# A change to a kernel

A Trainium2 kernel in raw Bass. Each change is traced through the code before it is run; then its result is given, and at the end why.

## The inputs

The reference program's inputs, by name, type and shape:

~~~text
L0_attn_hidden_states: float32 [4, 512, 512]
L0_attn_q_weight: float32 [512, 512]
L0_attn_q_scale: float32 [512]
L0_attn_k_weight: float32 [128, 512]
L0_attn_k_scale: float32 [128]
L0_attn_v_weight: float32 [128, 512]
L0_attn_v_scale: float32 [128]
L0_attn_o_weight: float32 [512, 512]
L0_attn_o_scale: float32 [512]
L0_ffn_w1: float32 [1792, 512]
L0_ffn_mean_w1: float32 [1792, 512]
L0_ffn_w2: float32 [512, 1792]
L0_ffn_mean_w2: float32 [512, 1792]
L0_ffn_w3: float32 [1792, 512]
L0_ffn_mean_w3: float32 [1792, 512]
~~~

## The kernel

This version passes the check below. Parts that the changes do not touch are left out, as marked.

~~~python
import numpy as np
import concourse.bass as bass
from concourse import mybir
from contextlib import ExitStack
FP32 = mybir.dt.float32
FP32R = mybir.dt.float32r
BF16 = mybir.dt.bfloat16
I32 = mybir.dt.int32
ALU = mybir.AluOpType
ACT = mybir.ActivationFunctionType
AX = mybir.AxisListType
P = 128
BATCH, SEQ, HID = 4, 512, 512
HEADS, KV_HEADS = 32, 8
HEAD_DIM = HID // HEADS
REP = HEADS // KV_HEADS
GROUPS = BATCH * KV_HEADS
INTER = 1792
KT = HID // P
TT = SEQ // P
NT = BATCH * TT
IT = INTER // P
QT, KTILE, VTILE, OT = 0, 4, 5, 6
WTILES = 10
BIT_IN = 768
EPS = 1e-5
FLT_MAX = float(np.finfo(np.float32).max)
GUARD = 1e6
SHIFT_MAX = 3e38
STACK = 96
SHIFT_ROW = 64
def positive(eng, sem, value):
    if not isinstance(value, int) or value > 0:
        eng.wait_ge(sem, value)
def settle(eng):
    eng.nop(nofuse=True)
Y_RING = 4
RING = 4
class Chain:
    def __init__(self, eng, sem):
        self.eng, self.sem, self.base, self.k, self.saved = eng, sem, 0, 0, 0
    def link(self, ins):
        ins.then_inc(self.sem, 1)
        self.k += 1
        self.eng.wait_ge(self.sem, self.base + self.k)
    def enter(self, i, per):
        self.saved, self.per = self.base + self.k, per
        self.base, self.k = self.saved + i * per, 0
    def leave(self, times):
        assert self.k == self.per, (self.k, self.per)
        self.base, self.k = self.saved + times * self.per, 0
def decoder_layer(nc, x, q_w, q_s, k_w, k_s, v_w, v_s, o_w, o_s, w1, m1, w2, m2, w3, m3, out):
    ctx = ExitStack()
    def sem(name):
        return ctx.enter_context(nc.semaphore(name))
    def sems(name, n):
        return [sem(f"{name}{i}") for i in range(n)]
    def region(scope):
        return lambda name, shape, dt=FP32: scope.enter_context(nc.sbuf_tensor(name, shape, dt))
    q_dram = nc.dram_tensor("q_parts", [GROUPS, 2, HEAD_DIM, REP, SEQ], FP32, kind="Internal").ap()
    k_dram = nc.dram_tensor("k_stack", [GROUPS, 4 * HEAD_DIM, SEQ], FP32, kind="Internal").ap()
    fac_dram = nc.dram_tensor("factors", [2, WTILES, P], FP32, kind="Internal").ap()
    u_dram = nc.dram_tensor("weighted_values", [BATCH, KT, 2 * REP, 2 * HEAD_DIM, SEQ], FP32, kind="Internal").ap()
    rec_dram = nc.dram_tensor("reciprocals", [BATCH, HEADS, SEQ], FP32, kind="Internal").ap()
    x1_dram = nc.dram_tensor("residual", [NT, P, HID], FP32, kind="Internal").ap()
# ... lines 66 to 79 left out
    v_sb = mid("v_sb", [P, GROUPS, TT, HEAD_DIM])
    with ExitStack() as scope:
        sb = region(scope)
        x_sb = sb("x_sb", [P, NT, HID])
        w_sgn = sb("w_sgn", [P, WTILES, HID], BF16)
        w_nat = sb("w_nat", [P, WTILES, HID])
        signs = sb("signs_qkv", [P, KT, BIT_IN], FP32R)
        scl = sb("scl", [P, WTILES])
        wstat = sb("wstat", [P, 6, WTILES])
        stats = sb("stats", [P, NT, 6])
        mv = sb("mv", [P, NT, 2])
        ve = sb("ve", [P, NT])
        rstd = sb("rstd", [P, NT])
        xn = [sb(f"xn{p}", [P, TT, HID]) for p in range(2)]
        xh = [sb(f"xh{p}", [P, KT, SEQ], FP32R) for p in range(2)]
        xl = [sb(f"xl{p}", [P, KT, SEQ], FP32R) for p in range(2)]
        yq = [w_nat[:, n, :] for n in range(Y_RING)]
        q_hi = sb("q_hi", [P, 5, SEQ], FP32R)
        q_lo = sb("q_lo", [P, 5, SEQ], FP32R)
        g_mask = [sb(f"g_mask{p}", [P, SEQ], I32) for p in range(2)]
        g_alt = [sb(f"g_alt{p}", [P, SEQ]) for p in range(2)]
    with ExitStack() as scope:
        sb = region(scope)
        q_slot = [sb(f"q_slot{s}", [STACK, REP, SEQ], FP32R) for s in range(4)]
        k_slot = [sb(f"k_slot{s}", [STACK, SEQ], FP32R) for s in range(4)]
        v_slot = [sb(f"v_slot{s}", [P, TT, 32]) for s in range(2)]
        nmx = [sb(f"nmx{s}", [P, REP * TT]) for s in range(2)]
        shift = [sb(f"shift{s}", [REP * TT, 2, P], FP32R) for s in range(2)]
        probs = [sb(f"probs{s}", [P, REP, SEQ]) for s in range(2)]
        u_sb = [sb(f"u_sb{s}", [P, SEQ]) for s in range(2)]
    until_c.close()
    late = region(ctx)
    wh = [late(f"wh{p}", [P, 2, HID], FP32R) for p in range(2)]
    wl = [late(f"wl{p}", [P, 2, HID], FP32R) for p in range(2)]
    dh = [late(f"dh{p}", [P, HID], FP32R) for p in range(2)]
    dl = [late(f"dl{p}", [P, HID], FP32R) for p in range(2)]
    w1T = late("w1T", [P, IT, HID])
    w3T = late("w3T", [P, IT, HID])
    w2T = late("w2T", [P, IT, HID])
    fxh = late("fxh", [P, KT, SEQ], FP32R)
    fxl = late("fxl", [P, KT, SEQ], FP32R)
    an = late("an", [P, TT, HID])
    ah = late("ah", [P, KT, SEQ], FP32R)
    al = late("al", [P, KT, SEQ], FP32R)
    x1 = late("x1", [P, TT, HID])
    oy = late("oy", [P, SEQ])
    o_mask = late("o_mask", [P, SEQ], I32)
    o_alt = late("o_alt", [P, SEQ])
    sums = late("sums", [P, P])
    st2 = late("st2", [P, TT, 6])
    mv2 = late("mv2", [P, TT, 2])
    ve2 = late("ve2", [P, TT])
    rstd2 = late("rstd2", [P, TT])
    with ExitStack() as scope:
        sb = region(scope)
        wn += [sb(f"wn{p}", [P, 3, HID]) for p in range(2, RING)]
        mn += [sb(f"mn{p}", [P, 3, HID]) for p in range(2, RING)]
    with ExitStack() as scope:
        sb = region(scope)
        gate = sb("gate", [P, SEQ])
        hh = [sb(f"hh{p}", [P, SEQ], FP32R) for p in range(2)]
        hl = [sb(f"hl{p}", [P, SEQ], FP32R) for p in range(2)]
        res = sb("res", [P, TT, HID])
    psum = ctx.enter_context(nc.psum_tensor("psum", [P, 8, 512], FP32))
    BANK = [psum[:, i, :] for i in range(8)]
    x_in = sems("x_in", BATCH)
    w_in = sems("w_in", 3)
    scl_in = sem("scl_in")
    const_ok = sem("const_ok")
    wstat_ok = sem("wstat_ok")
    sgn_ok = sem("sgn_ok")
    sgnT_ok = sem("sgnT_ok")
    signs_ok = sem("signs_ok")
    fac_out = sem("fac_out")
    fac_in = sem("fac_in")
    stat_ch = sem("stat_ch")
    rstd_ok = sem("rstd_ok")
    dve_ch = sem("dve_ch")
    xn_ok = sems("xn_ok", 2)
    xT_ok = sems("xT_ok", 2)
    xh_ok = sems("xh_ok", 2)
    xl_ok = sems("xl_ok", 2)
    q_mm = sem("q_mm")
    yq_ok = sem("yq_ok")
    yg_ok = sem("yg_ok")
    qh_ok = sem("qh_ok")
    ql_ok = sem("ql_ok")
    part_out = sems("part_out", 5)
    vT_mm = sem("vT_mm")
    v_ok = sem("v_ok")
    first_in = sems("first_in", 3)
    slot_in = sems("slot_in", 4)
    cleared = sem("cleared")
    slot_init = sem("slot_init")
    vs_ok = sem("vs_ok")
    s_mm = sem("s_mm")
    s_max = sem("s_max")
    mT_ok = sem("mT_ok")
    sh_hi = sem("sh_hi")
    sh_lo = sem("sh_lo")
    shift_in = sems("shift_in", 4)
    t_mm = sem("t_mm")
    exp_ok = sem("exp_ok")
    pv_mm = sem("pv_mm")
    u_ok = sem("u_ok")
    u_out = sems("u_out", 2)
    fw_in = sems("fw_in", 2)
    fd_ok = sem("fd_ok")
    fsum_ok = sem("fsum_ok")
    sums_in = sem("sums_in")
    rec_out = sem("rec_out")
    an_in = sem("an_in")
    x_again = sem("x_again")
    rec_ok = sem("rec_ok")
    aT_ok = sem("aT_ok")
    ah_ok = sem("ah_ok")
    al_ok = sem("al_ok")
    o_mm = sem("o_mm")
    oy_ok = sem("oy_ok")
    x1_ok = sem("x1_ok")
    x1_out = sem("x1_out")
    c_ch = sem("c_ch")
    ve2_ok = sem("ve2_ok")
    rstd2_ok = sem("rstd2_ok")
    xn2_ok = sem("xn2_ok")
    x2T_mm = sem("x2T_mm")
    fxh_ok = sem("fxh_ok")
    fxl_ok = sem("fxl_ok")
    dtot_ok = sem("dtot_ok")
    ctot_mm = sem("ctot_mm")
    coeff_ok = sem("coeff_ok")
    wn_in = sems("wn_in", RING)
    d_ok = sem("d_ok")
    sg_ok = sem("sg_ok")
    w_ok = sem("w_ok")
    wT_mm = sem("wT_mm")
    wT_ok = sem("wT_ok")
    wh_ok = sem("wh_ok")
    wl_ok = sem("wl_ok")
    dh_ok = sem("dh_ok")
    dl_ok = sem("dl_ok")
    g_mm = sem("g_mm")
    u_mm = sem("u_mm")
    silu_ok = sem("silu_ok")
    h_ok = sem("h_ok")
    hh_ok = sem("hh_ok")
    hl_ok = sem("hl_ok")
    d_mm = sem("d_mm")
    res_in = sem("res_in")
    res_ok = sem("res_ok")
    out_done = sem("out_done")
    WEIGHT_SETS = ((QT, 4), (KTILE, 2), (OT, 4))
    LAST_G = GROUPS - 1
    GATE, UP, DOWN = 0, 1, 2
    NORM_STEP = KT + TT
    LAG = 4
    MT = KTILE + 2
    CREDIT = 4
    S_AHEAD = 14
    S_USES = GROUPS * 8
    SUMS_STEP = (0, 3)
    ATTENDED_STEP = (2, 2)
    SPLIT_STEP = (2, 3)
    PROJECT_STEPS = [(3, 0), (3, 1), (3, 2), (3, 3)]
    NORM_TILES = (5, 6)
    MEAN_BANK = 0
    def att_bank(b, n):
        return n if isinstance(b, int) else 6 + n % 2
    def norm_bank(b, n):
        return (6, 7, 6, 7)[n] if isinstance(b, int) else (6, 7, GATE, UP)[n]
    block = ctx.enter_context(nc.Block())
    def load_group(eng, g, s, done):
        for copy in range(2):
            eng.dma_start(q_slot[s][32 * copy:32 * copy + 32].bitcast(FP32),
                         q_dram[bass.ds(g, 1)].rearrange("o l d j t -> (o l d) j t")
                         ).then_inc(done, 16)
        eng.dma_start(k_slot[s][0:SHIFT_ROW].bitcast(FP32),
                     k_dram[bass.ds(g, 1)].rearrange("o r t -> (o r) t")).then_inc(done, 16)
    @block.sync
    def _(sp):
# ... lines 260 to 264 left out
        for s in range(3):
            sp.nop(nofuse=True).then_inc(slot_in[s], 48)
        sp.wait_ge(wstat_ok, 5)
        sp.dma_start(fac_dram.rearrange("a w p -> p a w"), wstat[:, 3:5, :],
                     allow_slow_non_contiguous=True).then_inc(fac_out, 16)
        sp.wait_ge(fac_out, 16)
        sp.dma_start(fac_row[:].rearrange("p a t c -> p a (t c)"),
                     fac_dram[:, OT:].rearrange("a w p -> a (w p)").unsqueeze(0).to_broadcast([P, 2, KT * P])
                     ).then_inc(fac_in, 16)
        with sp.Fori(0, 2) as i:
            for p in range(2):
                b = 2 * i + p
# ... lines 277 to 290 left out
        def load_shift(g, s):
            for part, ready in enumerate((sh_hi, sh_lo)):
                sp.wait_ge(ready, g + 1)
                sp.dma_start(q_slot[s][SHIFT_ROW + part:SHIFT_ROW + part + 1].bitcast(FP32).rearrange("o j (t c) -> o (j t) c", c=P),
                             shift[s % 2][:, part, :].bitcast(FP32)).then_inc(shift_in[s], 16)
        def store_values(g, s):
            sp.wait_ge(u_ok, g + 1)
            sp.dma_start(u_dram.rearrange("b k r c t -> (b k r c) t")[bass.ds(P * g, P)], u_sb[s % 2][:]
                         ).then_inc(u_out[s % 2], 16)
# ... lines 300 to 304 left out
        def load_tile(e, w_dst, m_dst, done):
            for k, (w, m) in enumerate(((w1, m1), (w3, m3))):
                sp.dma_start(w_dst[:, k, :], w[bass.ds(e * P, P), :]).then_inc(done, 16)
                sp.dma_start(m_dst[:, k, :], m[bass.ds(e * P, P), :]).then_inc(done, 16)
            for w, dst in ((w2, w_dst), (m2, m_dst)):
                sp.dma_start(dst[:, 2, :].rearrange("p (t c) -> p t c", c=P),
                             w[:, bass.ds(e * P, P)].rearrange("(t p) c -> p t c", p=P)).then_inc(done, 16)
        def load_sums(b):
            settle(sp)
            for k in range(KT):
                sp.dma_start(sums[2 * REP * TT * k:2 * REP * TT * (k + 1)],
                             u_dram[bass.ds(b, 1), k, :, HEAD_DIM, :].rearrange("o r (q t) -> (o r) q t", q=TT)
                             ).then_inc(sums_in, 16)
        def load_batch(b):
# ... lines 319 to 322 left out
            sp.wait_ge(rec_ok, b + 1)
            settle(sp)
            sp.dma_start(rec_dram[bass.ds(b, 1)].rearrange("o h (q t) -> (o h q) t", q=TT), sums[:]).then_inc(rec_out, 16)
            sp.wait_ge(rec_out, 16 * (b + 1))
            settle(sp)
            for kt in range(KT):
                heads = rec_dram[bass.ds(b, 1), 2 * REP * kt:2 * REP * (kt + 1), :].rearrange("o h t -> (o h) t")
                sp.dma_start(al[:, kt, :].bitcast(FP32), heads.unsqueeze(1).to_broadcast([2 * REP, HEAD_DIM, SEQ])
                             ).then_inc(an_in, 16)
        def sp_steps(i, first=False, last=False):
            for s in range(4):
                g = 4 * i + s
                if s % 2 == 0 and not last:
                    h = s // 2
                    if not first:
                        sp.wait_ge(fsum_ok, 3 * (2 * i + h - 1))
                        settle(sp)
                    load_tile(2 * i + h, wn[h], mn[h], fw_in[h])
                if not (last and s > 0):
                    positive(sp, t_mm, 16 * g)
                    load_group(sp, g + 3, (s + 3) % 4, slot_in[(s + 3) % 4])
                if not (last and s == 3):
                    load_shift(g + 1, (s + 1) % 4)
                if last and s == 0:
                    for p in range(2):
                        sp.wait_ge(u_out[p], 16 * KV_HEADS // 2)
                    load_sums(0)
                if last and s == 1:
                    load_batch(0)
                if last and s >= 2:
                    if s == 2:
                        sp.wait_ge(fsum_ok, 3 * IT)
                    for e in range(2 * (s - 2), 2 * (s - 1)):
                        load_tile(e, wn[e], mn[e], wn_in[e])
                if not (first and s == 0):
                    store_values(g - 1, s + 3)
        sp_steps(0, first=True)
        with sp.Fori(1, GROUPS // 4 - 1) as i:
            sp_steps(i)
        sp_steps(GROUPS // 4 - 1, last=True)
        store_values(LAST_G, 3)
        def store_residual(b):
            sp.wait_ge(x1_ok, 4 * (b + 1))
            settle(sp)
            sp.dma_start(x1_dram[bass.ds(4 * b, 4)].rearrange("t p c -> p t c"), x1[:]).then_inc(x1_out, 16)
        for e in range(RING, IT):
            sp.wait_ge(wT_mm, 3 * (e - RING + 1))
            load_tile(e, wn[e % RING], mn[e % RING], wn_in[e % RING])
        store_residual(0)
        for p in range(2):
            sp.wait_ge(u_out[p], 16 * GROUPS // 2)
        def finish_batch(b):
            settle(sp)
            sp.wait_ge(x1_out, 16 * (b + 1))
            settle(sp)
            sp.dma_start(res[:], x1_dram[bass.ds(4 * b, TT)].rearrange("t p c -> p t c")).then_inc(res_in, 16)
            for t in range(TT):
                sp.wait_ge(res_ok, CREDIT + 4 * b + t + 1)
                settle(sp)
                sp.dma_start(out[bass.ds(b, 1), t * P:(t + 1) * P, :].rearrange("o p c -> (o p) c"),
                             res[:, t, :]).then_inc(out_done, 16)
        sp.wait_ge(wT_mm, 3 * IT)
        with sp.Fori(0, BATCH - 1) as b:
            load_sums(b + 1)
            sp.wait_ge(x2T_mm, 4 * (b + 1))
            settle(sp)
            sp.wait_ge(x1_out, 16 * (b + 1))
            settle(sp)
            sp.wait_ge(xn2_ok, 4 * (b + 1))
            settle(sp)
            sp.wait_ge(o_mm, 4 * (b + 1))
            settle(sp)
            load_batch(b + 1)
            store_residual(b + 1)
            finish_batch(b)
            sp.wait_ge(out_done, 64 * (b + 1))
            settle(sp)
        finish_batch(BATCH - 1)
        sp.wait_ge(out_done, 64 * BATCH)
    @block.gpsimd
    def _(pool):
        nc.gpsimd.memset(ident[:], 0.0).then_inc(const_ok, 1)
        pool.wait_ge(const_ok, 1)
        nc.gpsimd.affine_select(out=ident[:], in_=ident[:], compare_op=ALU.not_equal, fill=1.0, base=0,
                                pattern=[[-1, P]], channel_multiplier=1).then_inc(const_ok, 1)
        pool.wait_ge(const_ok, 2)
        nc.gpsimd.tensor_copy(ident16[:], ident[:]).then_inc(const_ok, 1)
        nc.gpsimd.memset(half[:], -0.5).then_inc(const_ok, 1)
        nc.gpsimd.memset(ones[:], 1.0).then_inc(const_ok, 1)
        pool.wait_ge(const_ok, 5)
        pool.wait_ge(stat_ch, 2 * NT + 1)
        nc.gpsimd.tensor_tensor(rstd[:], ve[:], half[:], ALU.pow).then_inc(rstd_ok, 1)
        for p in range(2):
            pool.wait_ge(xn_ok[p], 8)
        for s in range(4):
            nc.gpsimd.memset(q_slot[s][SHIFT_ROW:STACK].bitcast(FP32), 0.0).then_inc(slot_init, 1)
        for m in range(5):
            pool.wait_ge(part_out[m], 2 * 64)
        for g in range(3):
            load_group(nc.gpsimd, g, g, first_in[g])
        def clear_shift(g, s):
            settle(pool)
            nc.gpsimd.memset(q_slot[s][SHIFT_ROW:SHIFT_ROW + 2].bitcast(FP32), 0.0).then_inc(cleared, 1)
        def fill_values(g, s):
            settle(pool)
            nc.gpsimd.tensor_copy(v_slot[s][:, :, 0:HEAD_DIM],
                                  v_sb[:, bass.ds(g, 1), :, :].rearrange("p o t d -> p (o t) d")).then_inc(vs_ok, 1)
        pool.wait_ge(slot_init, 14)
        pool.wait_ge(v_ok, BATCH)
        fill_values(0, 0)
        fill_values(1, 1)
        def pool_steps(i, first=False, last=False):
            for s in range(4):
                g = 4 * i + s
                if s % 2 == 1 and not last:
                    h = s // 2
                    pool.wait_ge(vs_ok, g + 1)
                    settle(pool)
                    pool.wait_ge(fw_in[h], 96 * (i + 1))
                    nc.gpsimd.tensor_tensor(wn[h][:], wn[h][:], mn[h][:], ALU.subtract).then_inc(fd_ok, 1)
                    pool.wait_ge(fd_ok, 2 * i + h + 1)
                if not (first and s == 0):
                    if not (last and s > 0):
                        pool.wait_ge(t_mm, 16 * g)
                        pool.wait_ge(vs_ok, g + 1)
                        clear_shift(g + 3, (s + 3) % 4)
                    if not (last and s == 3):
                        pool.wait_ge(pv_mm, 4 * g)
                        if not (last and s > 0):
                            pool.wait_ge(cleared, g)
                        fill_values(g + 1, (s + 1) % 2)
        pool_steps(0, first=True)
        with pool.Fori(1, GROUPS // 4 - 1) as i:
            pool_steps(i)
        pool_steps(GROUPS // 4 - 1, last=True)
        def norm_factor(b):
            pool.wait_ge(ve2_ok, b + 1)
            nc.gpsimd.tensor_tensor(rstd2[:], ve2[:], half[:, 0:TT], ALU.pow).then_inc(rstd2_ok, 1)
        for e in range(IT):
            pool.wait_ge(wn_in[e % RING], 96 * (e // RING + 1))
            nc.gpsimd.tensor_tensor(wn[e % RING][:], wn[e % RING][:], mn[e % RING][:], ALU.subtract).then_inc(d_ok, 1)
            if e == RING - 1:
                norm_factor(0)
        def split_down(b, e, src, parity):
            n = IT * b + e
            pool.wait_ge(d_mm, CREDIT + n - 1)
            settle(pool)
            nc.gpsimd.tensor_copy(dh[parity][:], w2T[:, bass.ds(src, 1), :].rearrange("p o c -> p (o c)")
                                  ).then_inc(dh_ok, 1)
        pool.wait_ge(wT_ok, 3 * IT)
        with pool.Fori(0, BATCH - 1) as b:
            for e in range(LAG + NORM_STEP + 1):
                split_down(b, e, e, e % 2)
            norm_factor(b + 1)
            for e in range(LAG + NORM_STEP + 1, IT):
                split_down(b, e, e, e % 2)
        with pool.Fori(0, IT // 2) as i:
            for p in range(2):
                split_down(BATCH - 1, 2 * i + p, 2 * i + p, p)
    @block.scalar
    def _(act):
        act.nop(nofuse=True).then_inc(silu_ok, CREDIT)
        act.nop(nofuse=True).then_inc(yq_ok, CREDIT)
        def load_weight(src, t0, tiles, done):
            act.dma_start(w_nat[:, t0:t0 + tiles, :], src.rearrange("(t p) c -> p t c", p=P)).then_inc(done, 16)
        load_weight(q_w, QT, 4, w_in[0])
        load_weight(k_w, KTILE, 1, w_in[1])
        load_weight(v_w, VTILE, 1, w_in[1])
        load_weight(o_w, OT, 4, w_in[2])
        for src, t0, tiles in ((q_s, QT, 4), (k_s, KTILE, 1), (v_s, VTILE, 1), (o_s, OT, 4)):
            act.dma_start(scl[:, t0:t0 + tiles], src.rearrange("(t p) -> p t", p=P),
                          allow_slow_non_contiguous=True).then_inc(scl_in, 16)
        for n, (t0, tiles) in enumerate(WEIGHT_SETS):
            act.wait_ge(wstat_ok, n + 1)
            for m in range(t0, t0 + tiles):
                nc.scalar.activation(w_sgn[:, m, :], w_nat[:, m, :], ACT.Sign,
                                     scale=wstat[:, 2, m:m + 1]).then_inc(sgn_ok, 1)
            for m in range(t0, t0 + tiles):
                act.wait_ge(sgnT_ok, m + 1)
                dst = signs[:, :, m * P:(m + 1) * P] if m < OT else signs_o[:, :, (m - OT) * P:(m - OT + 1) * P]
                src = BANK[m % 4].bitcast(BF16)[:, 0:HID].rearrange("p (t c) -> p t c", c=P)
                nc.scalar.activation(dst, src, ACT.Copy).then_inc(signs_ok, 1)
        act.wait_ge(wstat_ok, 5)
        def scale_tile(b, m, slot):
            n = MT * b + m
            act.wait_ge(q_mm, n + 1)
            act.wait_ge(yg_ok, CREDIT + n + 1 - Y_RING)
            nc.scalar.activation(yq[slot], BANK[4 + m % 3], ACT.Copy, scale=wstat[:, 3, m:m + 1]).then_inc(yq_ok, 1)
        def hi_tile(b, m):
            act.wait_ge(yg_ok, CREDIT + MT * b + m + 1)
            act.wait_ge(part_out[m], 64 * (b + 1))
            nc.scalar.activation(q_hi[:, m, :], g_alt[m % 2][:], ACT.Copy).then_inc(qh_ok, 1)
        def values_out(b):
            act.wait_ge(vT_mm, CREDIT + b + 1)
            nc.scalar.activation(v_sb[:, bass.ds(KV_HEADS * b, KV_HEADS), :, :],
                                 BANK[7].rearrange("p (t h d) -> p h t d", t=TT, d=HEAD_DIM), ACT.Copy).then_inc(v_ok, 1)
        with act.Fori(0, 2) as i:
            for p in range(2):
                for kt in range(KT):
                    act.wait_ge(xT_ok[p], CREDIT + 4 * i + kt + 1)
                    nc.scalar.activation(xh[p][:, kt, :], BANK[kt], ACT.Copy).then_inc(xh_ok[p], 1)
            for p in range(2):
                b = 2 * i + p
                for m in range(MT):
                    scale_tile(b, m, (MT * p + m) % Y_RING)
                    if m > 0:
                        hi_tile(b, m - 1)
                    if p == 1 and m == 1:
                        values_out(b - 1)
            values_out(2 * i + 1)
        act.wait_ge(v_ok, BATCH)
        def hi_attended(b, kt):
            act.wait_ge(aT_ok, 4 * b + kt + 1)
            positive(act, o_mm, 4 * b)
            nc.scalar.activation(ah[:, kt, :], an[:, kt, :], ACT.Copy).then_inc(ah_ok, 1)
        def hi_norm(b, kt):
            act.wait_ge(x2T_mm, 4 * b + kt + 1)
            positive(act, u_mm, IT * b)
            nc.scalar.activation(fxh[:, kt, :], BANK[norm_bank(b, kt)], ACT.Copy).then_inc(fxh_ok, 1)
        def signs_of(e):
            act.wait_ge(d_ok, e + 1)
            nc.scalar.activation(wn[e % RING][:], wn[e % RING][:], ACT.Sign).then_inc(sg_ok, 1)
        def act_steps(base, first=False, last=False):
            for s in range(4):
                g = base + s
                for kt in range(TT):
                    for j in range(REP):
                        act.wait_ge(t_mm, 16 * g + 4 * kt + j + 1)
                        if j == 0:
                            positive(act, pv_mm, 4 * g + kt - 1)
                        nc.scalar.activation(probs[kt % 2][:, j, :], BANK[4 + j % 2], ACT.Exp,
                                             scale=HEAD_DIM ** -0.5).then_inc(exp_ok, 1)
                        if kt == 0 and j == REP - 1 and not (first and s == 0):
                            reused = None if first and s < 3 else 4 * 2 * base + 16 * ((s - 3) // 2 + 1)
                            copy_u(g - 1, s - 1, reused)
                    if last and (s, kt) == SPLIT_STEP:
                        for k in range(KT):
                            hi_attended(0, k)
                    if last and s == 3 and kt < 2:
                        signs_of(kt)
        def copy_u(g, s, reused):
            act.wait_ge(pv_mm, 4 * g + 4)
            if reused is not None:
                act.wait_ge(u_out[s % 2], reused)
            nc.scalar.activation(u_sb[s % 2][:], BANK[6], ACT.Copy).then_inc(u_ok, 1)
        act_steps(0, first=True)
        with act.Fori(1, GROUPS // 4 - 1) as i:
            act_steps(4 * i)
        act_steps(GROUPS - 4, last=True)
        copy_u(LAST_G, 3, 16 * (GROUPS // 2 - 1))
        def weights_out(e):
            for k, dst in enumerate((w1T, w3T, w2T)):
                act.wait_ge(wT_mm, 3 * e + k + 1)
                nc.scalar.activation(dst[:, e, :], BANK[3 * (e % 2) + k], ACT.Copy).then_inc(wT_ok, 1)
        for e in range(2, IT):
            signs_of(e)
            if e == 2:
                for p in range(2):
                    act.wait_ge(u_out[p], 16 * GROUPS // 2)
                weights_out(0)
            weights_out(e - 1)
            if e in NORM_TILES:
                n = 2 * NORM_TILES.index(e)
                hi_norm(0, n)
                hi_norm(0, n + 1)
        weights_out(IT - 1)
        def hi_gate_up(n, src, parity):
            if n is not None:
                act.wait_ge(u_mm, n - 1)
            for k, w in enumerate((w1T, w3T)):
                nc.scalar.activation(wh[parity][:, k, :], w[:, bass.ds(src, 1), :].rearrange("p o c -> p (o c)"),
                                     ACT.Copy).then_inc(wh_ok, 1)
        def act_tile(b, e, nxt, p):
            n = IT * b + e
            act.wait_ge(g_mm, n + 1)
            act.wait_ge(hl_ok, CREDIT + n)
            nc.scalar.activation(gate[:], BANK[GATE], ACT.Silu).then_inc(silu_ok, 1)
            act.wait_ge(h_ok, CREDIT + n + 1)
            act.wait_ge(d_mm, CREDIT + n - 1)
            nc.scalar.activation(hh[p][:], gate[:], ACT.Copy).then_inc(hh_ok, 1)
            if nxt is not None:
                hi_gate_up(n + 2, nxt, p)
        act.wait_ge(wT_ok, 3 * IT)
        for p in range(2):
            hi_gate_up(None, p, p)
        with act.Fori(0, BATCH - 1) as b:
            for e in range(IT):
                act_tile(b, e, (e + 2) % IT, e % 2)
                if LAG <= e < LAG + KT:
                    hi_attended(b + 1, e - LAG)
            for kt in range(KT):
                hi_norm(b + 1, kt)
        with act.Fori(0, IT // 2 - 1) as i:
            for p in range(2):
                act_tile(BATCH - 1, 2 * i + p, 2 * i + p + 2, p)
        for e in range(IT - 2, IT):
            act_tile(BATCH - 1, e, None, e % 2)
    @block.vector
    def _(dve):
        dve.nop(nofuse=True).then_inc(h_ok, CREDIT)
        dve.nop(nofuse=True).then_inc(yg_ok, CREDIT)
        dve.nop(nofuse=True).then_inc(ql_ok, CREDIT)
        dve.nop(nofuse=True).then_inc(xl_ok[0], CREDIT)
        dve.nop(nofuse=True).then_inc(xl_ok[1], CREDIT)
        dve.nop(nofuse=True).then_inc(hl_ok, CREDIT)
        dve.nop(nofuse=True).then_inc(res_ok, CREDIT)
        v = nc.vector
        chain = Chain(dve, dve_ch)
        def token_stats(b):
            dve.wait_ge(x_in[b], 16)
            for t in range(TT * b, TT * (b + 1)):
                v.bn_stats(stats[:, t, :], x_sb[:, t, :]).then_inc(stat_ch, 1)
        for n, (t0, tiles) in enumerate(WEIGHT_SETS):
            token_stats(n)
            c = slice(t0, t0 + tiles)
            dve.wait_ge(w_in[n], (16, 32, 16)[n])
            chain.link(v.tensor_reduce(wstat[:, 0, c], w_nat[:, c, :], AX.X, ALU.add, apply_absolute_value=True))
            chain.link(v.tensor_scalar(wstat[:, 1, c], wstat[:, 0, c], 1.0 / HID, 1e-8, ALU.mult, ALU.max))
            v.reciprocal(wstat[:, 2, c], wstat[:, 1, c]).then_inc(wstat_ok, 1)
        token_stats(BATCH - 1)
        dve.wait_ge(stat_ch, NT)
        for t in range(NT):
            v.bn_aggr(mv[:, t, :], stats[:, t, :]).then_inc(stat_ch, 1)
        dve.wait_ge(stat_ch, 2 * NT)
        v.tensor_scalar(ve[:], mv[:, :, 1], EPS, None, ALU.add).then_inc(stat_ch, 1)
        dve.wait_ge(scl_in, 64)
        chain.link(v.tensor_tensor(wstat[:, 5, :], wstat[:, 1, :], scl[:], ALU.mult))
        v.tensor_scalar(wstat[:, 3, :], wstat[:, 5, :], -FLT_MAX, FLT_MAX, ALU.max, ALU.min).then_inc(wstat_ok, 1)
        chain.link(v.tensor_scalar(wstat[:, 0, :], wstat[:, 5, :], 0.0, 0.0, ALU.mult, ALU.is_equal))
        v.tensor_scalar(wstat[:, 4, :], wstat[:, 0, :], -1.0, 1.0, ALU.mult, ALU.add).then_inc(wstat_ok, 1)
        dve.wait_ge(sgnT_ok, WTILES)
        for s in range(4):
            v.memset(k_slot[s][SHIFT_ROW:STACK].bitcast(FP32), 0.0).then_inc(slot_init, 1)
        for s in range(2):
            v.memset(v_slot[s][:, :, HEAD_DIM:], 1.0).then_inc(slot_init, 1)
        dve.wait_ge(slot_init, 6)
        for s in range(4):
            v.memset(k_slot[s][SHIFT_ROW:SHIFT_ROW + 2].bitcast(FP32), 1.0).then_inc(slot_init, 1)
        dve.wait_ge(wstat_ok, 5)
        dve.wait_ge(rstd_ok, 1)
        def norm(i, p):
            for t in range(TT):
                tile = 4 * (2 * i + p) + t
                dve.wait_ge(xT_ok[p], CREDIT + 4 * i)
                v.tensor_scalar(xn[p][:, t, :], x_sb[:, bass.ds(tile, 1), :].rearrange("p o c -> p (o c)"),
                                mv[:, bass.ds(tile, 1), 0:1].rearrange("p o c -> p (o c)"),
                                rstd[:, bass.ds(tile, 1)], ALU.subtract, ALU.mult).then_inc(xn_ok[p], 1)
        def guard(b, m, slot):
            y, alt, mask = yq[slot], g_alt[m % 2][:], g_mask[m % 2][:]
            dve.wait_ge(yq_ok, CREDIT + MT * b + m + 1)
            if m == 1:
                dve.wait_ge(vT_mm, CREDIT + b)
            else:
                dve.wait_ge(ql_ok, CREDIT + 5 * b + max(m - 1, 0))
            v.tensor_scalar(alt, y, GUARD, -GUARD, ALU.min, ALU.max)
            chain.link(v.tensor_scalar(mask, y, wstat[:, 4, m:m + 1], 0.0, ALU.mult, ALU.is_equal))
            settle(dve)
            v.copy_predicated(alt, mask, y).then_inc(yg_ok, 1)
        def lo_tile(b, m):
            dve.wait_ge(qh_ok, 5 * b + m + 1)
            v.tensor_tensor(q_lo[:, m, :], g_alt[m % 2][:], q_hi[:, m, :].bitcast(FP32), ALU.subtract).then_inc(ql_ok, 1)
        with dve.Fori(0, 2) as i:
            chain.enter(i, 2 * MT)
            for p in range(2):
                norm(i, p)
            for p in range(2):
                for kt in range(KT):
                    dve.wait_ge(xh_ok[p], 4 * i + kt + 1)
                    v.tensor_tensor(xl[p][:, kt, :], BANK[kt], xh[p][:, kt, :].bitcast(FP32),
                                    ALU.subtract).then_inc(xl_ok[p], 1)
            for p in range(2):
                for m in range(MT):
                    guard(2 * i + p, m, (MT * p + m) % Y_RING)
                    if m > 0:
                        lo_tile(2 * i + p, m - 1)
            chain.leave(2)
        def maxima(base, nn):
            rel, j, half_tile = nn // 8, nn % 8 // 2, nn % 2
            c = j * TT + 2 * half_tile
            dve.wait_ge(s_mm, 8 * base + nn + 1)
            pair = psum[:, 2 * half_tile:2 * half_tile + 2, :]
            v.tensor_reduce(nmx[rel % 2][:, c:c + 2], pair, AX.X, ALU.max, negate=True).then_inc(s_max, 1)
        def split_shift(g, s, reused):
            dve.wait_ge(mT_ok, g + 1)
            if reused is not None:
                dve.wait_ge(shift_in[(s + 2) % 4], reused)
            src = BANK[7][0:REP * TT, 0:P]
            v.tensor_scalar(shift[s % 2][:, 0, :], src, -SHIFT_MAX, SHIFT_MAX, ALU.max, ALU.min).then_inc(sh_hi, 1)
            dve.wait_ge(sh_hi, g + 1)
            v.scalar_tensor_tensor(shift[s % 2][:, 1, :], src, -SHIFT_MAX, shift[s % 2][:, 0, :].bitcast(FP32),
                                   ALU.max, ALU.subtract).then_inc(sh_lo, 1)
        def invert_sums(b):
            dve.wait_ge(sums_in, 64 * (b + 1))
            v.reciprocal(sums[:], sums[:]).then_inc(rec_ok, 1)
        def attended(b, kt):
            if kt == 0:
                dve.wait_ge(an_in, 128 * (b + 1))
            v.tensor_tensor(an[:, kt, :], an[:, kt, :], al[:, kt, :].bitcast(FP32), ALU.mult).then_inc(aT_ok, 1)
        def lo_attended(b, kt):
            dve.wait_ge(ah_ok, 4 * b + kt + 1)
            v.tensor_tensor(al[:, kt, :], an[:, kt, :], ah[:, kt, :].bitcast(FP32), ALU.subtract).then_inc(al_ok, 1)
        def lo_norm(b, kt):
            dve.wait_ge(fxh_ok, 4 * b + kt + 1)
            v.tensor_tensor(fxl[:, kt, :], BANK[norm_bank(b, kt)], fxh[:, kt, :].bitcast(FP32), ALU.subtract
                            ).then_inc(fxl_ok, 1)
        def residual(b, t, chain):
            row = [fac_row[:, a, :, :].rearrange("p t c -> p (t c)") for a in range(2)]
            y = oy[:]
            dve.wait_ge(o_mm, 4 * b + t + 1)
            v.tensor_tensor(y, BANK[att_bank(b, t)], row[0], ALU.mult).then_inc(oy_ok, 1)
            dve.wait_ge(oy_ok, 4 * b + t + 1)
            chain.link(v.tensor_tensor(o_alt[:], y, y, ALU.is_equal))
            chain.link(v.scalar_tensor_tensor(o_alt[:], o_alt[:], GUARD, y, ALU.mult, ALU.min))
            v.tensor_scalar(o_alt[:], o_alt[:], -GUARD, None, ALU.max)
            chain.link(v.scalar_tensor_tensor(o_mask[:], y, 0.0, row[1], ALU.mult, ALU.is_equal))
            settle(dve)
            chain.link(v.copy_predicated(o_alt[:], o_mask[:], y))
            if t == 0:
                dve.wait_ge(x_again, 16 * (b + 1))
            v.tensor_tensor(x1[:, t, :], x1[:, t, :], o_alt[:], ALU.add).then_inc(x1_ok, 1)
            dve.wait_ge(x1_ok, 4 * b + t + 1)
            chain.link(v.bn_stats(st2[:, t, :], x1[:, t, :]))
        def second_norm(b, chain):
            settle(dve)
            for t in range(TT):
                last = v.bn_aggr(mv2[:, t, :], st2[:, t, :])
            chain.link(last)
            v.tensor_scalar(ve2[:], mv2[:, :, 1], EPS, None, ALU.add).then_inc(ve2_ok, 1)
            dve.wait_ge(rstd2_ok, b + 1)
            dve.wait_ge(al_ok, 4 * (b + 1))
            for t in range(TT):
                v.tensor_scalar(an[:, t, :], x1[:, t, :], mv2[:, t, 0:1], rstd2[:, t:t + 1],
                                ALU.subtract, ALU.mult).then_inc(xn2_ok, 1)
        per_batch = TT * 5 + 1
        c_chain = Chain(dve, c_ch)
        def weight_means():
            dve.wait_ge(fac_in, 16)
            dve.wait_ge(fsum_ok, 3 * IT)
            v.tensor_reduce(dtot[:], dsum[:], AX.X, ALU.add).then_inc(dtot_ok, 1)
            dve.wait_ge(ctot_mm, 1)
            v.tensor_scalar(coeff[:], BANK[MEAN_BANK][:, 0:3], 1.0 / (INTER * HID), None, ALU.mult).then_inc(coeff_ok, 1)
        def dve_steps(i, first=False, last=False):
            base = 4 * i
            for s in range(4):
                g = base + s
                for kt in range(TT):
                    for a in range(2):
                        nn = 8 * s + 2 * kt + a + S_AHEAD
                        if not (last and nn >= 32):
                            maxima(base, nn)
                        if s % 2 == 1 and kt != 2 and a == 1 and not last:
                            k = min(kt, 2)
                            dve.wait_ge(fd_ok, 2 * i + s // 2 + 1)
                            v.tensor_reduce(dsum[:, k, bass.ds(2 * i + s // 2, 1)], wn[s // 2][:, k, :], AX.X, ALU.add,
                                            apply_absolute_value=True).then_inc(fsum_ok, 1)
                        if kt == 2 and a == 0 and not (last and s == 3):
                            n = s + 1
                            reused = None if first and s == 0 else 32 * i + (32 if n >= 2 else 0)
                            split_shift(g + 1, n % 4, reused)
                    if last and (s, kt) == SUMS_STEP:
# ... lines 783 to 796 left out
        dve_steps(0, first=True)
        with dve.Fori(1, GROUPS // 4 - 1) as i:
            dve_steps(i)
        dve_steps(GROUPS // 4 - 1, last=True)
        dve.wait_ge(coeff_ok, 1)
        for e in range(IT):
            slot = e % RING
            dve.wait_ge(sg_ok, e + 1)
            for k in range(3):
                v.scalar_tensor_tensor(wn[slot][:, k, :], wn[slot][:, k, :], coeff[:, k:k + 1], mn[slot][:, k, :],
                                       ALU.mult, ALU.add).then_inc(w_ok, 1)
            if e == 1:
                residual(0, TT - 1, c_chain)
            if e == RING - 1:
                second_norm(0, c_chain)
            if e in NORM_TILES:
# ... lines 813 to 815 left out
        def lo_gate_up(done, src, parity):
            for k, w in enumerate((w1T, w3T)):
                dve.wait_ge(wh_ok, done + k + 1)
                v.tensor_tensor(wl[parity][:, k, :], w[:, bass.ds(src, 1), :].rearrange("p o c -> p (o c)"),
                                wh[parity][:, k, :].bitcast(FP32), ALU.subtract).then_inc(wl_ok, 1)
        def dve_tile(b, e, src, nxt, p):
            n = IT * b + e
            dve.wait_ge(silu_ok, CREDIT + n + 1)
            dve.wait_ge(u_mm, n + 1)
            v.tensor_tensor(gate[:], gate[:], BANK[UP], ALU.mult).then_inc(h_ok, 1)
            dve.wait_ge(hh_ok, n + 1)
            v.tensor_tensor(hl[p][:], gate[:], hh[p][:].bitcast(FP32), ALU.subtract).then_inc(hl_ok, 1)
            dve.wait_ge(dh_ok, n + 1)
            v.tensor_tensor(dl[p][:], w2T[:, bass.ds(src, 1), :].rearrange("p o c -> p (o c)"),
                            dh[p][:].bitcast(FP32), ALU.subtract).then_inc(dl_ok, 1)
            if nxt is not None:
                lo_gate_up(2 * (n + 2), nxt, p)
        def results(b):
            dve.wait_ge(d_mm, CREDIT + IT * (b + 1))
            dve.wait_ge(res_in, 16 * (b + 1))
            for t in range(TT):
                v.tensor_tensor(res[:, t, :], BANK[DOWN + t], res[:, t, :], ALU.add).then_inc(res_ok, 1)
        for p in range(2):
            lo_gate_up(2 * p, p, p)
        with dve.Fori(0, BATCH - 1) as b:
            c_chain.enter(b, per_batch)
            for e in range(IT):
                dve_tile(b, e, e, (e + 2) % IT, e % 2)
# ... lines 844 to 855 left out
            results(b)
            c_chain.leave(BATCH - 1)
        with dve.Fori(0, IT // 2 - 1) as i:
            for p in range(2):
                dve_tile(BATCH - 1, 2 * i + p, 2 * i + p, 2 * i + p + 2, p)
# ... lines 861 to 864 left out
    def _(pe):
# ... lines 866 to 878 left out
        def transpose_values_in(b):
            pe.wait_ge(yg_ok, CREDIT + MT * (b + 1))
            for t in range(TT):
                last = tr(BANK[7][:, t * P:(t + 1) * P], g_alt[1][:, t * P:(t + 1) * P], ident[:])
            last.then_inc(vT_mm, 1)
        with pe.Fori(0, 2) as i:
            for p in range(2):
                pe.wait_ge(xn_ok[p], 4 * (i + 1))
# ... lines 887 to 891 left out
            for p in range(2):
                b = 2 * i + p
                pe.wait_ge(xl_ok[p], CREDIT + 4 * (i + 1))
                for m in range(MT):
                    pe.wait_ge(yq_ok, CREDIT + MT * b + m - 2)
                    w = slice(m * P, (m + 1) * P)
                    for kt in range(KT):
# ... lines 899 to 923 left out
        def transpose_maxima(g, s):
            pe.wait_ge(s_max, 8 * g + 8)
            positive(pe, sh_lo, g)
            tr(BANK[7][0:REP * TT, 0:P], nmx[s % 2][:], ident[:]).then_inc(mT_ok, 1)
        def shifted_scores(i, s, kt, j):
            g = 4 * i + s
            if kt == 0 and j == 0:
                pe.wait_ge(shift_in[s], 32 * (i + 1))
            positive(pe, exp_ok, 16 * g + 4 * kt + j - 1)
            mm(BANK[4 + j % 2], k_slot[s][:, kt * P:(kt + 1) * P], q_slot[s][:, j, :],
               start=True, stop=True).then_inc(t_mm, 1)
        def weigh_values(g, s, kt):
            pe.wait_ge(exp_ok, 16 * g + 4 * kt + 4)
            if kt == 0:
                pe.wait_ge(vs_ok, g + 1)
                positive(pe, u_ok, g)
            for j in range(REP):
                last = mm(psum[32 * j:32 * j + 32, 6, :], v_slot[s % 2][:, kt, :], probs[kt % 2][:, j, :],
                          start=(kt == 0), stop=(kt == TT - 1))
            last.then_inc(pv_mm, 1)
        def project(b, t):
            if t == 0:
                pe.wait_ge(al_ok, 4 * (b + 1))
                positive(pe, fxl_ok, 4 * b)
            if t >= 2 and not isinstance(b, int):
                pe.wait_ge(oy_ok, 4 * b + t - 1)
            for kt in range(KT):
                mm(BANK[att_bank(b, t)], ah[:, kt, t * P:(t + 1) * P], signs_o[:, kt, :], start=(kt == 0), stop=False)
                last = mm(BANK[att_bank(b, t)], al[:, kt, t * P:(t + 1) * P], signs_o[:, kt, :],
                          start=False, stop=(kt == KT - 1))
            last.then_inc(o_mm, 1)
        def transpose_norm(b, kt):
            if kt == 0:
                pe.wait_ge(xn2_ok, 4 * (b + 1))
                pe.wait_ge(oy_ok, 4 * (b + 1))
            if kt >= 2:
                if isinstance(b, int):
                    pe.wait_ge(fxl_ok, kt - 1)
                else:
                    pe.wait_ge((silu_ok, h_ok)[kt - 2], CREDIT + IT * b)
            for t in range(TT):
                last = tr(BANK[norm_bank(b, kt)][:, t * P:(t + 1) * P], an[:, t, kt * P:(kt + 1) * P], ident[:])
            last.then_inc(x2T_mm, 1)
# ... lines 967 to 998 left out
        pe_steps(0, first=True)
        with pe.Fori(1, GROUPS // 4 - 1) as i:
            pe_steps(i)
        pe_steps(GROUPS // 4 - 1, last=True)
        weigh_values(LAST_G, 3, TT - 1)
        pe.wait_ge(u_ok, GROUPS)
        for e in range(IT):
            for k in range(3):
# ... lines 1007 to 1011 left out
                for t in range(TT):
                    last = tr(BANK[3 * (e % 2) + k][:, t * P:(t + 1) * P], wn[e % RING][:, k, t * P:(t + 1) * P], ident[:])
                last.then_inc(wT_mm, 1)
            if e + 1 in NORM_TILES:
# ... lines 1016 to 1019 left out
        def three(o, lhs_hi, lhs_lo, rhs_hi, rhs_lo, first, final):
            mm(o, lhs_hi, rhs_hi, start=first, stop=False)
            mm(o, lhs_hi, rhs_lo, start=False, stop=False)
            return mm(o, lhs_lo, rhs_hi, start=False, stop=final)
        def gate_up(n, p, start=None):
            for k, (bank, used, done) in enumerate(((GATE, silu_ok, g_mm), (UP, h_ok, u_mm))):
                pe.wait_ge(wl_ok, 2 * n + k + 1)
                pe.wait_ge(used, CREDIT + n)
                for kt in range(KT):
                    c = slice(kt * P, (kt + 1) * P)
                    last = three(BANK[bank], wh[p][:, k, c], wl[p][:, k, c], fxh[:, kt, :], fxl[:, kt, :],
                                 kt == 0, kt == KT - 1)
                last.then_inc(done, 1)
        def down(n, p, first, final):
            pe.wait_ge(dl_ok, n + 1)
            pe.wait_ge(hl_ok, CREDIT + n + 1)
            for t in range(TT):
                c = slice(t * P, (t + 1) * P)
                last = three(BANK[DOWN + t], hh[p][:, c], hl[p][:, c], dh[p][:], dl[p][:], first, final)
            last.then_inc(d_mm, 1)
        with pe.Fori(0, BATCH - 1) as b:
            pe.wait_ge(fxl_ok, 4 * (b + 1))
            for e in range(IT):
# ... lines 1043 to 1057 left out
        down(n, 0, True, False)
        with pe.Fori(1, IT // 2) as i:
            for p in range(2):
                gate_up(n + 2 * i + p, p)
# ... lines 1062 to 1064 left out
_INS = ["L0_attn_hidden_states", "L0_attn_q_weight", "L0_attn_q_scale", "L0_attn_k_weight", "L0_attn_k_scale",
        "L0_attn_v_weight", "L0_attn_v_scale", "L0_attn_o_weight", "L0_attn_o_scale",
        "L0_ffn_w1", "L0_ffn_mean_w1", "L0_ffn_w2", "L0_ffn_mean_w2", "L0_ffn_w3", "L0_ffn_mean_w3"]
_OUTS = [((BATCH, SEQ, HID), "float32")]
def kernel(**inputs):
    import numpy as _np
    import concourse.bacc as _bacc
    from concourse import mybir as _mybir
    from concourse.bass_utils import run_bass_kernel_spmd as _run
    nc = _bacc.Bacc("TRN2", target_bir_lowering=False, num_devices=1)
    arrays, args = {}, []
    for name in _INS:
        a = _np.ascontiguousarray(inputs[name])
        arrays[f"in_{name}_dram"] = a
        args.append(nc.dram_tensor(f"in_{name}_dram", a.shape, _mybir.dt.from_np(a.dtype), kind="ExternalInput").ap())
    for i, (shape, dtype) in enumerate(_OUTS):
        dt = _mybir.dt.from_np(_np.dtype(dtype))
        args.append(nc.dram_tensor(f"out_{i}_dram", shape, dt, kind="ExternalOutput").ap())
# ... lines 1083 to 1086 left out
~~~

## The check

Each version is built for the chip and then run in the instruction-level simulator with its race detector on. The run must end, and the outputs must be finite and agree with the reference within bounds. A version can fail by a data race, a semaphore race, a deadlock, NaN or inf, wrong values, a read of memory that it has not written, or a refusal by the build. The simulator fills memory that was never written with NaN and refuses most reads of bytes that still belong to an earlier tile. The race detector takes semaphore waits and drains, with what follows from them, as order. Queue order serves between TensorE's matmuls and transposes, except in the row-tile case below; on another engine it does not order a compute instruction's write after an earlier compute instruction's read, whatever the distance. It also counts as data races, when nothing orders them, two engines on one PSUM bank and 32-partition quadrant, reads included; two matmuls from different row tiles of one tiling mode into one bank and quadrant; and two Pool instructions in which different Q7 cores both read or both write the same 16 partitions, the cores being counted from each operand's start partition. A wait on an engine's compute instruction covers its earlier compute instructions. Most reads of SBUF or PSUM bytes last written under another tensor's name are refused, padding included.

## Change 1, to the kernel above

~~~diff
--- before.py
+++ after.py
@@ -161,6 +161,7 @@
     xl_ok = sems("xl_ok", 2)
     q_mm = sem("q_mm")
     yq_ok = sem("yq_ok")
+    mask_ok = sem("mask_ok")
     yg_ok = sem("yg_ok")
     qh_ok = sem("qh_ok")
     ql_ok = sem("ql_ok")
@@ -461,7 +462,7 @@
         for e in range(IT):
             pool.wait_ge(wn_in[e % RING], 96 * (e // RING + 1))
             nc.gpsimd.tensor_tensor(wn[e % RING][:], wn[e % RING][:], mn[e % RING][:], ALU.subtract).then_inc(d_ok, 1)
-            if e == RING - 1:
+            if e == RING:
                 norm_factor(0)
         def split_down(b, e, src, parity):
             n = IT * b + e
@@ -558,8 +559,8 @@
                     if last and (s, kt) == SPLIT_STEP:
                         for k in range(KT):
                             hi_attended(0, k)
-                    if last and s == 3 and kt < 2:
-                        signs_of(kt)
+                    if last and s == 3 and kt >= 2:
+                        signs_of(kt - 2)
         def copy_u(g, s, reused):
             act.wait_ge(pv_mm, 4 * g + 4)
             if reused is not None:
@@ -675,14 +676,16 @@
             else:
                 dve.wait_ge(ql_ok, CREDIT + 5 * b + max(m - 1, 0))
             v.tensor_scalar(alt, y, GUARD, -GUARD, ALU.min, ALU.max)
-            chain.link(v.tensor_scalar(mask, y, wstat[:, 4, m:m + 1], 0.0, ALU.mult, ALU.is_equal))
+            v.tensor_scalar(mask, y, wstat[:, 4, m:m + 1], 0.0, ALU.mult, ALU.is_equal).then_inc(mask_ok, 1)
+            if m > 0:
+                lo_tile(b, m - 1)
+            dve.wait_ge(mask_ok, MT * b + m + 1)
             settle(dve)
             v.copy_predicated(alt, mask, y).then_inc(yg_ok, 1)
         def lo_tile(b, m):
             dve.wait_ge(qh_ok, 5 * b + m + 1)
             v.tensor_tensor(q_lo[:, m, :], g_alt[m % 2][:], q_hi[:, m, :].bitcast(FP32), ALU.subtract).then_inc(ql_ok, 1)
         with dve.Fori(0, 2) as i:
-            chain.enter(i, 2 * MT)
             for p in range(2):
                 norm(i, p)
             for p in range(2):
@@ -693,9 +696,6 @@
             for p in range(2):
                 for m in range(MT):
                     guard(2 * i + p, m, (MT * p + m) % Y_RING)
-                    if m > 0:
-                        lo_tile(2 * i + p, m - 1)
-            chain.leave(2)
         def maxima(base, nn):
             rel, j, half_tile = nn // 8, nn % 8 // 2, nn % 2
             c = j * TT + 2 * half_tile
~~~

### Trace

1. The diff, hunk by hunk.
 - A new semaphore `mask_ok`.
 - Pool: `norm_factor(0)` moves from e = 3 to e = 4. It touches `ve2`, `rstd2`, `rstd2_ok`.
 - ScalarE: in the last group, `signs_of(0)` and `signs_of(1)` move from kt = 0, 1 to kt = 2, 3. They touch `wn[0]`, `wn[1]`, `d_ok`, `sg_ok`.
 - VectorE: in `guard`, the mask op increments `mask_ok` instead of linking `dve_ch`. `lo_tile(b, m - 1)` now sits between the mask op and `copy_predicated`. It touches `g_mask`, `g_alt`, `yq`, `q_lo`.
 - `chain.enter` and `chain.leave`, with the old `lo_tile` call, go.

2. Semaphore supply. The printed names add up to about 113 with the new one, against 256 in the Trainium skill's overview page. No space question arises. `lo_tile` is defined after `guard`, but before the Fori that calls `guard`, so the name resolves.

3. `mask_ok` values. The wait is `MT * b + m + 1`, and only the mask op increments it, once per tile. Batch 0, m = 0: the count is 1, the wait is 1. Batch 2, m = 3: the count is 16, the wait is 12 + 4 = 16. Batch 3, m = 5: 24 and 24. VectorE waits before it issues the next mask op, so no other increment can meet the wait. With b = 2i + p the expression continues over both Fori trips.

4. What does that wait protect? `copy_predicated(alt, mask, y)` reads the mask and overwrites `alt`. The first `tensor_scalar` writes `alt` before the mask op, and a wait on the mask op covers it. The `lo_tile` in between uses the other parity of `g_alt` and `q_lo[:, m-1]`. `settle` stays in front of `copy_predicated`. Read-after-write and write-after-write are both ordered.

5. `lo_tile(b, m-1)` reads `g_alt[(m-1) % 2]`, written by `copy_predicated(m-1)`. It waits `qh_ok >= 5b + m`. ScalarE's `hi_tile(b, m-1)` gives that increment after `yg_ok >= CREDIT + 6b + m`, which is the end of `copy_predicated(m-1)`. The data is ready. The write to `q_lo[:, m-1]` follows the same `part_out` wait inside `hi_tile`.

6. Reuse of `g_alt`. Guard m waits `ql_ok >= CREDIT + 5b + max(m-1, 0)`. At m = 3, b = 0 the count 2 means `lo_tile(0)` and `lo_tile(1)`, the latter issued inside guard 2: `g_alt[1]` is free. At m = 5 the count 4 covers `lo_tile(3)`, issued inside guard 4. At m = 0, b = 1 the count 5 covers `lo_tile(0, 4)`, issued in guard 5. At m = 1 the wait is `vT_mm`, which covers PE's read of `g_alt[1]`, and guard 0's `ql_ok` wait covers the earlier `lo_tile(b-1, 3)`.

7. Reuse of `g_mask`. The mask op of tile m overwrites what `copy_predicated(m-2)` read. The `qh_ok` wait for tile m-2, now inside guard m-1, follows `yg_ok` of that tile. Across batches, mask 0 (m = 4 to m = 0) is covered by the `qh_ok` wait in guard 5. Mask 1 (m = 5 to m = 1) is covered by `vT_mm`, since PE waits for `yg_ok` of all six tiles. Write-after-read is ordered by waits, not by queue position.

8. Is there a cycle, since `yg_ok` of tile m now needs `qh_ok` of tile m-1? ScalarE issues `scale_tile(b, m)`, then `hi_tile(b, m-1)`. The scale needs `yg_ok >= CREDIT + n - 3`: for n = 5 that is 2 completed tiles, and tiles 0 to 3 need no completed tile, only VectorE's opening `CREDIT`. `hi_tile(b, m-1)` needs `yg_ok` of tile m-1 only, plus `part_out` from batch b-1. For m = 5, `hi_tile(b, 4)` is issued in the same m = 5 trip, before any `scale_tile` or `hi_tile` of batch b+1, so `copy_predicated(5)` and then `transpose_values_in(b)` can proceed. `values_out(b-1)` comes after `hi_tile(b, 0)` at m = 1 and needs only batch b-1's tiles. PE's placement of the transpose is left out, but its printed wait is on the previous batch's guards, which need nothing later. The printed waits form no cycle.

9. `ql_ok` of tile 4 used to cover `copy_predicated(5)` also; now it does not. Does a later tensor over the same bytes rely on that? The last `copy_predicated(5)` reads `yq[(6+5) % 4]` = `yq[3]`. Relative to the scope's start, `w_nat` begins at 32768 + 10240 = 43008, so `yq[3]` is bytes 49152 to 51200. In the next scope `q_slot` takes 32768, `k_slot` 8192, `v_slot` 1024, `nmx` 128, `shift` 2048, so `probs[0]` spans 44160 to 52352 and lies over it. ScalarE writes `probs[0]` after `values_out(3)`, which waited `vT_mm`, which followed all `yg_ok`. `shift` reaches only into `yq[0]`, read last by tile m = 2 of batch 3, and VectorE waits for its `qh_ok`. `g_mask` and `g_alt` start near 146328, above `u_sb`'s end at 64640. This closes.

10. Removed chain bookkeeping. The removed `enter(i, 2 * MT)` matched one link per guard, 12 per trip. Both the links and the enter/leave pair are gone. The earlier links keep their base of 0, and `dve_ch` is no longer incremented in the loop. A later use of `chain` would still count consistently; the printed later uses take `c_chain`.

11. `norm_factor(0)` at e = 4. VectorE stops in `second_norm(0)` after tile 3, waiting `rstd2_ok >= 1`. Pool must first pass `wn_in[0] >= 96 * 2`. SP loads tile 4 after `wT_mm >= 3`, the PE transposes of tile 0. Those take VectorE's `w_ok` increments of tile 0, issued before `second_norm`, and banks 0 to 2. Those banks were consumed by earlier residual and `coeff` work of VectorE, all queued before e = 3; lines 1007 to 1011 are left out. SP's load for e = 4 stands before `store_residual(0)`, so SP is not blocked by `x1_ok`. ScalarE signs tile 3 after `weights_out(0)` and `weights_out(1)`, at most, and `d_ok >= 4` needs only Pool's first four tiles. Then `ve2_ok` arrives and Pool computes `rstd2`. No cycle. IT = 14, so e = 4 occurs once, and `rstd2_ok` becomes 1 as before.

12. The added Pool neighbours at e = 4 are the subtract into `wn[0]` and the pow into `rstd2`: different bytes, all operands from partition 0. `ve2` is read under `ve2_ok`. VectorE reads `rstd2` after `rstd2_ok`. No new race appears.

13. `signs_of` moved later. Its only printed consumer is the VectorE loop after `dve_steps`, at `sg_ok >= e + 1`. `d_ok` and the in-place write on `wn[0]` and `wn[1]` keep their order. The order of signs 0, 1, then 2 is kept, so counts 1, 2, 3 still name the right tiles. The exps now in front of the signs no longer depend on Pool's `d_ok`, which loosens the order. `copy_u(LAST_G, ...)` follows as before, and PE's last `weigh_values` needs only the exps. Nothing closes into a wait cycle.

14. Weighing. The riskiest new order is `lo_tile` before `copy_predicated`. It is closed for liveness by `hi_tile(b, m - 1)` being issued right after `scale_tile(b, m)`, and for data by `dve.wait_ge(mask_ok, MT * b + m + 1)`. The Pool move is closed by SP's `wT_mm` wait needing only tile 0. No fault stands in the printed lines; what remains is the left-out PE and SP code. The forecast is a pass.

Verdict before the run: it passes the check (chance of passing: 92 in 100).

### Result

The version passed the check.

## Why change 1 passed

A near version failed with a data race:

~~~text
RaceCondition: Serialization hazard (Pool instruction with Q7 core 4 writing SBUF partitions 64-79 then Pool instruction with Q7 core 0 writing SBUF partitions 64-79): the earlier instruction is Pool instruction #35 and engine Pool is only synchronized with Pool instructions through #33 when the current instruction issues; two Q7 cores both reading, or both writing, the same 16 SBUF partitions at the same time can corrupt data and hang the Pool engine (seen on trn2 hardware). Make the Pool engine wait for the earlier instruction's completion before it issues the current one.
Earlier instruction:
[cut]
~~~

From that version to this one:

~~~diff
--- before.py
+++ after.py
@@ -414,14 +414,4 @@
         pool.wait_ge(stat_ch, 2 * NT + 1)
         nc.gpsimd.tensor_tensor(rstd[:], ve[:], half[:], ALU.pow).then_inc(rstd_ok, 1)
-        pool.wait_ge(wstat_ok, 5)
-        with pool.Fori(0, 2) as i:
-            for p in range(2):
-                for m in range(MT):
-                    n = MT * (2 * i + p) + m
-                    pool.wait_ge(yq_ok, CREDIT + n + 1)
-                    pool.wait_ge(yg_ok, CREDIT + n - 1)
-                    settle(pool)
-                    nc.gpsimd.tensor_scalar(g_mask[m % 2][:], yq[(MT * p + m) % Y_RING], wstat[:, 4, m:m + 1], 0.0,
-                                            ALU.mult, ALU.is_equal).then_inc(mask_ok, 1)
         for p in range(2):
             pool.wait_ge(xn_ok[p], 8)
@@ -686,5 +676,8 @@
             else:
                 dve.wait_ge(ql_ok, CREDIT + 5 * b + max(m - 1, 0))
-            chain.link(v.tensor_scalar(alt, y, GUARD, -GUARD, ALU.min, ALU.max))
+            v.tensor_scalar(alt, y, GUARD, -GUARD, ALU.min, ALU.max)
+            v.tensor_scalar(mask, y, wstat[:, 4, m:m + 1], 0.0, ALU.mult, ALU.is_equal).then_inc(mask_ok, 1)
+            if m > 0:
+                lo_tile(b, m - 1)
             dve.wait_ge(mask_ok, MT * b + m + 1)
             settle(dve)
@@ -694,5 +687,4 @@
             v.tensor_tensor(q_lo[:, m, :], g_alt[m % 2][:], q_hi[:, m, :].bitcast(FP32), ALU.subtract).then_inc(ql_ok, 1)
         with dve.Fori(0, 2) as i:
-            chain.enter(i, 2 * MT)
             for p in range(2):
                 norm(i, p)
@@ -705,7 +697,4 @@
                 for m in range(MT):
                     guard(2 * i + p, m, (MT * p + m) % Y_RING)
-                    if m > 0:
-                        lo_tile(2 * i + p, m - 1)
-            chain.leave(2)
         def maxima(base, nn):
             rel, j, half_tile = nn // 8, nn % 8 // 2, nn % 2
~~~

The new order could most easily have broken where `lo_tile(b, m - 1)` stands between the mask op and `copy_predicated`. `dve.wait_ge(mask_ok, MT * b + m + 1)` completes both writes, `alt` and mask, before the copy. `hi_tile(b, m - 1)` needs `yg_ok` of tile m-1 and its `part_out` wait, and nothing from guard m, so no cycle forms.

The near version made the mask on Pool. Its loop waited `pool.wait_ge(yg_ok, CREDIT + n - 1)`, so the last trip, n = 23, covered masks only through n = 21. After it came only `pool.wait_ge(xn_ok[p], 8)`, which covers no later mask, and then `memset(q_slot[s][SHIFT_ROW:STACK]...)`. The mask starts at partition 0, so core 4 writes 64-79. The memset starts at 64, so core 0 writes 64-79. The message says #35 is open and #33 is covered; these are likely masks n = 23 and n = 21, since the pair's code is cut.

In the passing version the Pool instruction before the memsets is the `rstd` pow. Its completion is implied: VectorE runs `dve.wait_ge(rstd_ok, 1)` before `norm`, and Pool waits for `xn_ok`. The deciding rule, cores counted from each operand's start partition, comes from the check and the message. The Trainium skill's GPSIMD page adds that consecutive Pool instructions are no barrier between cores.

On a chip. No chip run of this version is shown, and a pass in the simulator leaves that open.

The trace in hindsight. The forecast was right. Steps 4 to 8 decided it: mask data, buffer reuse and liveness all close on printed waits. The recount agrees: 113 semaphores, `mask_ok` 16 at b = 2, m = 3, `yq[3]` at 49152 to 51200, `probs[0]` at 44160 to 52352, `g_mask` near 146328. The pass settles, for the simulator, the doubts on left-out lines: the PE transpose placement in step 8, and the bank consumption in step 11. Step 10 said only what printed later uses show. The trace never looked at the `q_slot` memsets' start partition of 64; the change left that order intact.

To carry over. When an elementwise op moves between VectorE and Pool, check the next Pool instruction whose operand starts at another partition: a wait or an explicit drain on Pool must cover every earlier Pool instruction in which a different core wrote the same 16 partitions that it writes, or read the same 16 that it reads, the last loop trips included.
